# A change to a kernel

A Trainium2 kernel in raw Bass. Each change is traced through the code before it is run; then its result is given, and at the end why.

## The inputs

From the reference program:

~~~python
kernel_name = 'mk_recurrent_d2_jaxref_r8_34a7ce'
~~~

The reference program's inputs, by name, type and shape:

~~~text
L0_attn_x: float32 [4, 1024, 128]
L0_attn_k1: float32 [16, 128]
L0_attn_k2: float32 [16, 128]
L0_attn_k3: float32 [16, 128]
L0_attn_a1: float32 [16, 64, 1]
L0_attn_a2: float32 [16, 64, 1]
L0_attn_b1: float32 [16, 64, 1]
L0_attn_b2: float32 [16, 64, 1]
L0_attn_c: float32 [16, 64, 1]
L0_attn_value_weight: float32 [16, 128, 64]
L0_attn_output_weight: float32 [16, 128, 64]
L0_ffn_norm_w: float32 [128]
L0_ffn_w_macro: float32 [4, 128]
L0_ffn_w_micro: float32 [4, 2, 128]
L0_ffn_w1: float32 [8, 256, 128]
L0_ffn_w2: float32 [8, 128, 256]
L1_attn_rby: float32 [3]
L1_attn_Wq: float32 [128, 128]
L1_attn_bq: float32 [128]
L1_attn_Wk: float32 [128, 128]
L1_attn_bk: float32 [128]
L1_attn_Wv: float32 [128, 128]
L1_attn_bv: float32 [128]
L1_attn_Wo: float32 [128, 128]
L1_attn_bo: float32 [128]
L1_attn_ln_gamma: float32 [128]
L1_attn_ln_beta: float32 [128]
L1_ffn_wqkv: float32 [2, 128, 1536]
L1_ffn_q_scale: float32 [2, 64]
L1_ffn_k_scale: float32 [2, 64]
L1_ffn_wo: float32 [2, 512, 128]
L1_ffn_ln_g: float32 [2, 128]
L1_ffn_ln_b: float32 [2, 128]
L1_ffn_w1: float32 [2, 128, 682]
L1_ffn_b1: float32 [2, 682]
L1_ffn_w2: float32 [2, 341, 128]
L1_ffn_b2: float32 [2, 128]
~~~

## The kernel

This version passes the check below. Parts that the changes do not touch are left out, as marked.

~~~python
from contextlib import ExitStack
import numpy as np
import concourse.bass as bass
from concourse import mybir
from concourse.alu_op_type import AluOpType as ALU
ACT = mybir.ActivationFunctionType
F32 = mybir.dt.float32
BF16 = mybir.dt.bfloat16
I32 = mybir.dt.int32
AX = mybir.AxisListType.X
B, N, W = 4, 1024, 128
P = 128
T = N // P
HALF = 512
# ... lines 15 to 17 left out
CH = HA // P
E, F = 8, 256
NG, EPG = 4, 2
LOOPS = 2
# ... lines 22 to 30 stand in the diff
DEPTH = 2
HC = [(c, min(P, HID - c)) for c in range(0, HID, P)]
KEYS = 2 * WIN
TWO_PI = 2.0 * np.pi
# ... lines 35 to 39 left out
def build(nc, d, out):
    with ExitStack() as ctx:
        def sb(name, shape, dt=F32):
            return ctx.enter_context(nc.sbuf_tensor(name, shape, dt))
        def sem(name):
            return ctx.enter_context(nc.semaphore(name))
        PS = ctx.enter_context(nc.psum_tensor("PS", [P, 8, HALF], F32))
        def pair(i):
            return PS[:, i:i + 2, :].rearrange("p a n -> p (a n)")
# ... lines 49 to 51 left out
        ident, upper, last_row, ones = res["ident"], res["upper"], res["last_row"], res["ones"]
# ... lines 53 to 64 left out
        x_in = sb("x_in", [P, T, W])
        xf = sb("xf", [P, T, W])
        s_at = sb("s_at", [P, T, W])
        zz = sb("zz", [P, T, W])
        x1 = sb("x1", [P, T, W])
# ... lines 70 to 72 left out
        xa, s1 = s_at, zz
# ... lines 74 to 83 left out
        def take(shape, dt=F32, at=None):
            n = int(np.prod(shape))
            words = n if dt == F32 else (n + 1) // 2
            if at is None:
                at = used[0]
                used[0] += words
            assert at + words <= 22528, (shape, at, words)
            v = arena[:, at:at + words]
            if dt == BF16:
                v = v.bitcast(BF16)
            names = " ".join(f"d{i}" for i in range(len(shape)))
            return v.rearrange(f"p ({names}) -> p {names}", **{f"d{i}": s for i, s in enumerate(shape)})
        nrow = take([N])
        u_a = take([2, N])
        u_k = take([2, N])
        sinb = take([2, N])
        ang = take([T, W // 2])
        ang_k = take([T, W // 2])
# ... lines 102 to 107 stand in the diff
        rsum = take([T, H0])
        alpha = take([T, H0])
        den0 = take([T, H0])
# ... lines 111 to 118 left out
        hs = take([4, N])
# ... lines 120 to 129 left out
        sw = take([T])
        um = take([T, NG])
        ue = take([T, NG])
# ... lines 133 to 140 stand in the diff
        at = pb_at
        qkf = take([2, N], F32, at); at += 2 * N
        qkr = take([2, N], F32, at); at += 2 * N
        qk3 = take([2, 3, N], BF16, at)
# ... lines 145 to 167 stand in the diff
        vl = take([T, INNER])
        vz = take([T, INNER])
        ssq = take([T, 2 * HL])
# ... lines 171 to 175 left out
        after = used[0]
        pl = take([3, 2, 4, KEYS])
        pt = take([2, 2, 4, P])
        olT = x_in[:].rearrange("p (q c) n -> p q c n", c=4)
        part = [take([2 * INNER], F32, after + i * 2 * INNER) for i in range(4)]
        hT = take([N], F32, after + 4 * 2 * INNER)
        flat = [v[:].rearrange("p t w -> p (t w)") for v in (tmp, x_in, s_at, tmp2)]
        qk_a = part[0:2] + flat[0:2]
        qk_b = flat[2:4]
        qk_sq = part[2:4]
        used[0] = 4 * (WIN + N)
        gl = take([2, N])
# ... lines 188 to 194 stand in the diff
        cleared dve_step act_step arrive""".split()
# ... lines 196 to 202 stand in the diff
                n[0] += 1
# ... lines 204 to 211 stand in the diff
            eng.drain().then_inc(S["arrive"], 1)
            eng.wait_ge(go, b + 1)
        block = ctx.enter_context(nc.Block())
        @block.sync
        def _(sp):
            for name, _, _ in RESIDENT:
                sp.dma_start(res[name][:], d[name]).then_inc(S0["w_loaded"], 16)
# ... lines 219 to 224 stand in the diff
            with sp.Fori(0, B) as b:
                x_next = d["x"][bass.ds(b + 1, 1)].rearrange("a (t p) w -> p (a t) w", p=P)
                ob_ = out[bass.ds(b, 1)].rearrange("a (t p) w -> p (a t) w", p=P)
# ... lines 228 to 287 stand in the diff
                sp.wait_ge(S["xf"], (2 * DEPTH - 1) * T)
                sp.dma_start(x_in[:], x_next).then_inc(x_loaded, 16)
                sp.wait_ge(S["obuf"], 1)
                sp.dma_start(ob_, tmp2[:]).then_inc(out_done, 16)
                sp.wait_ge(S["arrive"], ENGINES)
                for n in names:
                    if n not in l0_names:
                        sp.sem_clear(S[n])
                sp.sem_inc(go, 1)
                sp.wait_ge(out_done, b * 16 + 16)
                sp.sem_inc(S["out_gone"], 1)
            sp.wait_ge(x_loaded, 16 * (B + 1))
        @block.gpsimd
        def _(pool):
            with pool.Fori(0, B) as b:
                for t in range(T):
# ... lines 304 to 309 stand in the diff
                        if l * E + e:
# ... lines 311 to 338 stand in the diff
                        if t < T:
                            v = qk_a[u % 4]
                            pool.wait_ge(S["rotb"], u + 1)
# ... lines 342 to 355 left out
                    pool.wait_ge(S["xf"], (2 * l + 1) * T)
                    pool.wait_ge(S["hT"], 4 * l + 4)
                    pool.tensor_tensor(tmp2[:], xf[:], bc(res["b2f"][:, l], [P, T, W], 1), ALU.add)\
# ... lines 359 to 361 left out
        def _(act):
            act.wait_ge(S0["dve0"], 1)
            for i in range(2):
                for c in range(CH):
                    n = i * CH + c
                    act.wait_ge(S0["u_ready"], n + 1)
                    if n >= 2:
                        act.wait_ge(S0["p_ps"], n - 1)
                    act.activation(sinb[:, n % 2], u_a[:, n % 2], ACT.Sin, scale=6.283185).then_inc(S0["sn"], 1)
            act.wait_ge(S0["u_ready"], 2 * CH + 1)
            act.activation(pe_tok.rearrange("p t (f s) -> p t f s", s=2)[:, :, :, 0], ang, ACT.Sin)\
                .then_inc(S0["act0"], 1)
            act.activation(pe_tok.rearrange("p t (f s) -> p t f s", s=2)[:, :, :, 1], ang_k, ACT.Sin)\
                .then_inc(S0["act0"], 1)
            act.wait_ge(S0["p_read2"], 1)
            act.activation(p2e[:], p2s, ACT.Exp).then_inc(S0["act0"], 1)
            act.wait_ge(S0["act0"], 3)
            with act.Fori(0, B) as b:
                link = stepper(act, S["act_step"])
                for i in range(2):
                    act.wait_ge(S["xnT_ps"], 4 * i + 4)
                    act.copy(xT[:, i * HALF:i * HALF + HALF], PS[:, 6 + i, :]).then_inc(S["xnT"], 1)
                act.wait_ge(S["clipped"], 1)
                act.activation(ex, cl, ACT.Exp).then_inc(S["ex"], 1)
                for t in range(T):
# ... lines 387 to 389 left out
                    act.copy(csb[:, t % 2], pair(4 + 2 * (t % 2))).then_inc(S["csb"], 1)
                for t in range(T):
# ... lines 392 to 394 left out
                    act.copy(oT[:, t % 2].rearrange("p c n -> p (c n)"), pair(2 * (t % 2))).then_inc(S["oT"], 1)
# ... lines 396 to 399 left out
                for l in range(LOOPS):
# ... lines 401 to 405 left out
                    act.activation(re, re, ACT.Exp).then_inc(S["rt_ex"], 1)
                    for c in range(FC):
# ... lines 408 to 411 left out
                        act.activation(hs[:, c % 4], pair(2 * (c % 2)), ACT.Silu).then_inc(S["hs"], 1)
                act.wait_ge(S["z"], LOOPS * E)
                act.activation(tmp[:], zz[:], ACT.Silu).then_inc(S["g0"], 1)
                for i in range(2):
                    act.wait_ge(S["xaT_ps"], 4 * i + 4)
                    act.copy(xT[:, i * HALF:i * HALF + HALF], PS[:, i, :]).then_inc(S["xaT"], 1)
                for qk in range(2):
                    act.wait_ge(S["q_ps" if qk == 0 else "k_ps"], 1)
                    if qk == 0:
                        act.activation(qkf[:, 0], pair(2), ACT.Identity, bias=bqc, scale=cq).then_inc(S["qkf"], 1)
                    else:
                        act.activation(qkf[:, 1], pair(4), ACT.Identity, bias=res["bk"][:, 0:1]).then_inc(S["qkf"], 1)
                for qk in range(2):
                    act.wait_ge(S["qkf"], qk + 1)
                    act.copy(qk3[:, qk, 0], qkf[:, qk]).then_inc(S["bf1"], 1)
                for qk in range(2):
# ... lines 428 to 452 stand in the diff
                            k, tt = u - 4, t - 4
                            act.wait_ge(S["kq_ps"], 2 * k + 1)
                            act.copy(qT[:, :, P * tt:P * tt + P], PS[:, 6, :].rearrange("p (c n) -> p c n", c=4))\
                                .then_inc(S["kq"], 1)
                            act.wait_ge(S["kq_ps"], 2 * k + 2)
                            act.copy(kT[:, :, WIN + P * tt:WIN + P * tt + P],
                                     PS[:, 7, :].rearrange("p (c n) -> p c n", c=4)).then_inc(S["kq"], 1)
                        if t < T:
# ... lines 461 to 463 left out
                            act.activation(qk_sq[u % 2], pair(2 * (t % 2)), ACT.Square).then_inc(S["sq"], 1)
                            act.copy(vl[:, t], PS[:, 4 + t % 2, :]).then_inc(S["vl"], 1)
# ... lines 466 to 469 left out
                    for u in range(T + 4):
# ... lines 471 to 489 left out
                        if 3 <= u <= T + 2:
# ... lines 491 to 494 left out
                            act.copy(olT[:, q % 2], PS[:, 6, :].rearrange("p (c n) -> p c n", c=4))\
                                .then_inc(S["olT"], 1)
                    for i in range(2):
                        act.wait_ge(S["hT_ps"], 16 * l + 8 + 4 * i + 4)
                        act.activation(xT[:, i * HALF:i * HALF + HALF], PS[:, 1 + i, :], ACT.Identity,
                                       bias=res["ln_b"][:, l:l + 1], scale=res["ln_g"][:, l:l + 1])\
                            .then_inc(S["hT"], 1)
                    for i, (c, m) in enumerate(HC):
# ... lines 503 to 507 left out
                                       bias=res["b1g"][0:m, l * 3 + i:l * 3 + i + 1]).then_inc(S["gl"], 1)
                act.wait_ge(S["xf"], 2 * T * DEPTH)
                act.activation(tmp[:], xf[:], ACT.Silu).then_inc(S["gfin"], 1)
# ... lines 511 to 520 stand in the diff
                ins.then_inc(S0["dve0"], 1)
                dve.wait_ge(S0["dve0"], k0[0])
            link(dve.tensor_copy(identb[:], ident[:]))
# ... lines 524 to 526 left out
            for i in range(2):
                for c in range(CH):
                    n = i * CH + c
                    if n >= 2:
                        dve.wait_ge(S0["sn"], n - 1)
                    a, o = pa[:, 2 * i, c:c + 1], pa[:, 2 * i + 1, c:c + 1]
                    link(dve.tensor_scalar(u_a[:, n % 2], nrow, a, o, ALU.mult, ALU.add))
                    link(dve.tensor_scalar(u_k[:, n % 2], u_a[:, n % 2], MAGIC, MAGIC, ALU.add, ALU.subtract))
                    dve.tensor_tensor(u_a[:, n % 2], u_a[:, n % 2], u_k[:, n % 2], ALU.subtract)\
                        .then_inc(S0["u_ready"], 1)
# ... lines 537 to 549 left out
            dve.tensor_scalar(ang_k, ang_k, float(np.pi / 2), None, ALU.add).then_inc(S0["u_ready"], 1)
# ... lines 551 to 571 left out
            dve.wait_ge(S0["p_ps"], 2 * CH)
            link(dve.tensor_copy(p1.rearrange("p t h -> p (t h)"), PS[:, 0, 0:T * H0]))
            dve.tensor_scalar(p2s.rearrange("p t h -> p (t h)"), PS[:, 1, 0:T * H0], 20.0, -20.0, ALU.min, ALU.max)\
                .then_inc(S0["p_read2"], 1)
            dve.wait_ge(S0["act0"], 3)
# ... lines 577 to 604 left out
            with dve.Fori(0, B) as b:
# ... lines 606 to 647 left out
                for l in range(LOOPS):
# ... lines 649 to 683 left out
                    link(dve.tensor_tensor(cmp2, cmp2, bc(res["before"][:], sq4, 1), ALU.mult))
# ... lines 685 to 699 left out
                    link(dve.tensor_tensor(comb[:, :, :, 1], selw, comb[:, :, :, 0], ALU.subtract))
                    for e in range(E):
# ... lines 702 to 705 left out
                        dve.tensor_tensor(ym[:, e % 2], pair(4 + 2 * (e % 2)).rearrange("p (t w) -> p t w", w=W),
# ... lines 707 to 710 left out
                    dve.tensor_tensor(zz[:], zz[:], ym[:, (E - 1) % 2], ALU.add).then_inc(S["z"], 1)
                dve.wait_ge(S["g0"], 1)
                link(dve.tensor_tensor(tmp[:], tmp[:], s_at[:], ALU.mult))
                dve.tensor_tensor(x1[:], x_in[:], tmp[:], ALU.add).then_inc(S["x1"], 1)
                dve.wait_ge(S["x1"], 1)
                layer_norm(x1, xn2, 1e-5, "xn2")
                dve.wait_ge(S["xn2"], T)
                dve.tensor_tensor(xa[:], xn2[:], pe_tok[:], ALU.add).then_inc(S["xa"], 1)
                for qk in range(2):
                    dve.wait_ge(S["bf1"], qk + 1)
# ... lines 721 to 727 stand in the diff
                        .then_inc(S["vaug"], 1)
# ... lines 729 to 757 stand in the diff
                        dve.wait_ge(S["hT_ps"], 16 * l + 4 * i + 4)
                        n = HALF - i
                        dve.tensor_copy(hT[64:P, HALF * i + 1:HALF * i + 1 + n], PS[64:P, 1 + i, 0:n])\
                            .then_inc(S["hT_late"], 1)
                shifted_half(0)
                dve.wait_ge(S["on_moved"], 128 * NGRP)
# ... lines 764 to 767 left out
                link(dve.tensor_tensor(tmp.rearrange("p t w -> p (t w)"), pair(6), xa.rearrange("p t w -> p (t w)"),
# ... lines 769 to 771 left out
                for l in range(DEPTH):
                    xs = xn2 if l == 0 else xf
# ... lines 774 to 793 left out
                    for t in range(T + 1):
# ... lines 795 to 797 left out
                        if t >= 1:
                            k = t - 1
                            dve.wait_ge(S["sq"], u)
                            dve.tensor_reduce(ssq[:, k], qk_sq[(u - 1) % 2].rearrange("p (h c) -> p h c", c=DL),
                                              AX, ALU.add).then_inc(S["ssq"], 1)
# ... lines 803 to 812 left out
                    def late_half(t):
                        dve.wait_ge(S["sh_ps"], l * T + t + 1)
                        dve.tensor_copy(tmp[:, t, 64:W], PS[:, 7, W:W + 64]).then_inc(S["hcp_v"], 1)
                        dve.wait_ge(S["xf"], 2 * T * l + t + 1)
                        dve.tensor_copy(tmp[:, t, 0:64], xf[:, t, 0:64]).then_inc(S["hcp_v"], 1)
# ... lines 818 to 820 left out
                    for u in range(T + 5):
# ... lines 822 to 837 left out
                        if u >= 5:
# ... lines 839 to 842 left out
                            dve.tensor_tensor(xf[:, t], xs[:, t], PS[:, 7, 0:W], ALU.add).then_inc(S["xf"], 1)
# ... lines 844 to 863 left out
                    for i in range(2):
# ... lines 865 to 867 left out
                        dve.tensor_tensor(o, v, PS[:, 7 if i == 0 else 0, :], ALU.add).then_inc(S["xf"], T // 2)
                    dve.wait_ge(S["xf"], 2 * T * (l + 1))
# ... lines 870 to 872 left out
                dve.tensor_tensor(tmp2[:], tmp[:], x1[:], ALU.add).then_inc(S["obuf"], 1)
                meet(dve, b)
        @block.tensor
        def _(pe):
            def mm(o, w, v, start=True, stop=True, **kw):
                return pe.matmul(o, w, v, start=start, stop=stop, **kw)
            pe.wait_ge(S0["w_loaded"], 16 * len(RESIDENT))
            for i in range(2):
                for c in range(CH):
                    n = i * CH + c
                    pe.wait_ge(S0["sn"], n + 1)
# ... lines 884 to 886 left out
                    ins.then_inc(S0["p_ps"], 1)
            pe.wait_ge(S0["p_read2"], 1)
# ... lines 889 to 894 left out
            with pe.Fori(0, B) as b:
# ... lines 896 to 912 left out
                mm(PS[:, 5, 0:T * H0], ones[:], rsum, start=False).then_inc(S["den_ps"], 1)
# ... lines 914 to 950 left out
                for l in range(LOOPS):
# ... lines 952 to 966 left out
                    def down(e):
# ... lines 968 to 973 left out
                        for t in range(T):
                            for i in range(2):
                                c = 2 * e + i
                                ins = mm(PS[:, 4 + 2 * (e % 2) + t // 4, W * (t % 4):W * (t % 4) + W],
# ... lines 978 to 986 left out
                pe.wait_ge(S["xa"], 1)
                transposes(xa, 0, None, "xaT_ps")
                pe.wait_ge(S["xaT"], 2)
                for i in range(2):
                    ins = mm(PS[:, 2 + i, :], res["wq"][:], xT[:, HALF * i:HALF * i + HALF])
                ins.then_inc(S["q_ps"], 1)
                for i in range(2):
                    ins = mm(PS[:, 4 + i, :], res["wk"][:], xT[:, HALF * i:HALF * i + HALF])
                ins.then_inc(S["k_ps"], 1)
                for t in range(T):
                    ins = mm(PS[:, 6 + t // 4, W * (t % 4):W * (t % 4) + W], xT[:, P * t:P * t + P], res["wv"][:])
# ... lines 998 to 1049 stand in the diff
                    for t in range(T):
                        ins = mm(PS[:, 6 + t // 4, W * (t % 4):W * (t % 4) + W], o_t[:, P * t:P * t + P], res["wo1"][:])
                    ins.then_inc(S["op_ps"], 1)
                for l in range(DEPTH):
                    xs = xn2 if l == 0 else xf
                    def shifted(t):
                        o = PS[:, 7, W:W + 64]
                        ins = mm(o, shift[:], xf[:, t, 64:W], stop=(t == 0))
                        if t:
                            ins = mm(o, shift_in[:], xf[:, t - 1, 64:W], start=False)
                        ins.then_inc(S["sh_ps"], 1)
                    if l:
                        pe.wait_ge(S["xf"], 2 * T * l)
                    else:
                        pe.wait_ge(S["xn2"], T)
                    transposes(xs, 1, None, "hT_ps")
# ... lines 1066 to 1072 stand in the diff
                            pe.wait_ge(S["vl"], u - 1)
                        w = res["wqkv"][:, l]
                        for i, bank in enumerate((2 * (t % 2), 2 * (t % 2) + 1, 4 + t % 2)):
                            ins = mm(PS[:, bank, :], hT[:, P * t:P * t + P], w[:, HALF * i:HALF * i + HALF])
                        ins.then_inc(S["qkv_ps"], 1)
                    def kq(t):
                        u = l * T + t
                        for i in range(2):
# ... lines 1081 to 1083 left out
                            for c in range(4):
                                ins = pe.transpose(PS[:, 6 + i, P * c:P * c + P],
                                                   qk_a[u % 4][:, HALF * i + P * c:HALF * i + P * c + P], ident[:])
                            ins.then_inc(S["kq_ps"], 1)
                    def scores(t):
# ... lines 1089 to 1091 left out
                        for r in range(2):
                            for b2 in range(2):
                                mm(PS[64 * b2:64 * b2 + 64, 2 * (n % 2) + r, :].rearrange("p (c k) -> p c k", k=KEYS),
                                   identb[64 * r:64 * r + 64, 64 * r:64 * r + 64],
                                   bc(band[64 * r:64 * r + 64, 0 if t == 0 else 1, b2], [64, 4, KEYS], 1), stop=False,
                                   tile_position=(64 * r, 64 * b2))
                        for c in range(4):
                            for r in range(2):
                                rows = slice(64 * r, 64 * r + 64)
# ... lines 1101 to 1119 left out
                    for u in range(T + 5):
# ... lines 1121 to 1148 left out
                        if 4 <= u <= T + 3:
# ... lines 1150 to 1152 left out
                            pe.wait_ge(S["xf"], 2 * T * l + t)
# ... lines 1154 to 1161 left out
                    pe.wait_ge(S["xf"], (2 * l + 1) * T)
# ... lines 1163 to 1166 left out
                    def second(k):
                        pe.wait_ge(S["hg"], 3 * l + k + 1)
                        c, m = HC[k]
                        for t in range(T):
                            ins = mm(PS[:, 7 if t < 4 else 0, W * (t % 4):W * (t % 4) + W], hg[0:m, k, P * t:P * t + P],
                                     res["wf2"][0:m, l, k], start=(k == 0 and t % 4 == 0), stop=(k == 2),
                                     skip_group_check=True)
# ... lines 1174 to 1237 left out
def layouts(i):
    f = np.float32
    def rows(v):
# ... lines 1241 to 1268 left out
    r["qk_scale"] = rows(np.stack([qs, np.roll(qs, DL // 2, -1)], 2))
# ... lines 1270 to 1275 left out
    for n, lo in (("b1a", 0), ("b1g", HID)):
        v = np.zeros((DEPTH, 3 * P), f)
        v[:, :HID] = a["L1_ffn_b1"][:, lo:lo + HID]
        r[n] = v.reshape(DEPTH * 3, P).T
    r["b2f"] = rows(a["L1_ffn_b2"])
    return {k: np.ascontiguousarray(v) for k, v in r.items()}
def kernel(**inputs):
    import concourse.bacc as _bacc
    from concourse.bass_utils import run_bass_kernel_spmd as _run
    nc = _bacc.Bacc("TRN2", target_bir_lowering=False, num_devices=1)
    arrays, d = {}, {}
    for name, v in {**constants(), **layouts(inputs)}.items():
# ... lines 1288 to 1295 stand in the diff
    return r.results[0]["out_x"]
~~~

## The check

Each version is built for the chip and then run in the instruction-level simulator with its race detector on. The run must end, and the outputs must be finite and agree with the reference within bounds. A version can fail by a data race, a semaphore race, a deadlock, NaN or inf, wrong values, a read of memory that it has not written, or a refusal by the build. The simulator fills memory that was never written with NaN and refuses most reads of bytes that still belong to an earlier tile.

## Change 1, to the kernel above

~~~diff
--- before.py
+++ after.py
@@ -22,9 +22,15 @@
 FC = E * F // P
 H1, DK = 16, 8
 GH, NGRP = 4, 4
-PARTS_W = 8
-KM = 96
-MROW = 96
+PARTS_W = 6
+Q_STACK = (0, 0, 0, 1, 1, 2)
+K_STACK = ((0, 3), (3, 2), (5, 1))
+STACK = DK * 6
+PIECES_M = 2
+HALVES = 2 * NGRP
+UNITS = HALVES * T
+MPH = 32
+AHEAD = MPH + 12
 HL, DL, WIN = 8, 64, 64
 INNER = HL * DL
 HID = W * 4 * 2 // 3
@@ -102,6 +108,7 @@
         rot_src = take([T, 4, DL])
         p2s = take([T, H0])
         band_f = take([2, 2, KEYS])
+        one_f = take([2, N], BF16)
         used[0] = 0
         cl = take([T, 48])
         ex = take([T, 48])
@@ -133,8 +140,8 @@
         first = take([T, NG])
         comb = take([T, NG, EPG])
         used[0] = 0
-        QS = take([2, GH, N], BF16)
-        KS = take([2, GH, N], BF16)
+        QS = take([NGRP, 2, N], BF16)
+        KS = take([NGRP, 2, N], BF16)
         vaug = take([T, H1, 32])
         pb_at = used[0]
         pb = take([8, N])
@@ -145,23 +152,9 @@
         on = tmp[:].rearrange("p t w -> p (t w)")
         den_t = tmp2[:].rearrange("p t w -> p (t w)")
         o_t = xT[:]
-        mxp = take([2, GH, T, 2])
-        mneg = take([2, GH * T])
-        mrs = take([2, P])
-        msp = take([2, 3, P], BF16)
-        ks3 = take([2, N], BF16)
-        q3a, q3b, k3a = [v[:].rearrange("p t w -> p (t w)").bitcast(BF16).rearrange("p (h n) -> p h n", n=N)
-                         for v in (x_in, xf, zz)]
-        Q_PIECES = [[QS[:, 0]], [QS[:, 1]], [q3a, q3b]]
-        K_PIECES = [[KS[:, 0]], [KS[:, 1]], [k3a, ks3]]
-        def slot(g):
-            return g % 3
-        def stacked(pieces, g, j):
-            ps = pieces[slot(g)]
-            per = GH // len(ps)
-            return ps[j // per][:, j % per]
-        def row_loads(g):
-            return sum(len(Q_PIECES[slot(k)]) for k in range(g + 1))
+        mxp = take([2, GH, T // 2, 2])
+        mneg = take([2, MPH // 2])
+        msp = take([2, PIECES_M, P], BF16)
         used[0] = 0
         kT = take([4, WIN + N])
         qT = take([4, N])
@@ -188,7 +181,7 @@
         hg = take([3, N])
         names = """out_gone xnT_ps xnT lg clipped ex rs den_ps ab v_ps cv u cum_ps csb t1 o oT_ps oT s_ps s
         xr xrT_ps xrT rt rt_read rt_in rt_ex up_ps hs y ym z g0 x1 xn2
-        xa xaT_ps xaT q_ps k_ps v1_ps qkf bf1 r1 bf2 bf3 vaug scr_w qs_loaded0 qs_loaded1 qs_loaded2 qs_loaded3 mx_ps mx mneg mT_ps m_read msp m_scr m_row
+        xa xaT_ps xaT q_ps k_ps v1_ps qkf bf1 r1 bf2 bf3 vaug scr_w qs_loaded0 qs_loaded1 qs_loaded2 qs_loaded3 mx_ps mx mneg mT_ps msp m_scr m_row
         st_ps p pv on on_moved otn xab op_ps x2 s1
         sh_ps hcp_v hT_ps hT hT_late qkv_ps sq rotb rqe qkr kq_ps kq vl s_lps ml p_exp pn ssq ssq_ok rq0 rot vz pt_ps pt o_lps olT ol_ps xf
         ffn_tile g_ps a_ps gl hg y2_ps xb gfin obuf
@@ -196,7 +189,7 @@
         l0_names = names[1:names.index("x1")]
         S = {n: sem(n) for n in names}
         go, x_loaded, out_done, xn_tiles = sem("go"), sem("x_loaded"), sem("out_done"), sem("xn_tiles")
-        S0 = {n: sem(n) for n in "w_loaded k_loaded dve0 act0 u_ready sn p_ps p_read2".split()}
+        S0 = {n: sem(n) for n in "w_loaded k_loaded one_set one_w dve0 act0 u_ready sn p_ps p_read2".split()}
         def stepper(eng, s):
             n = [0]
             def link(ins):
@@ -204,8 +197,17 @@
                 ins.then_inc(s, 1)
                 eng.wait_ge(s, n[0])
             return link
-        def max_bank(g, n):
-            return n % 8 if g == 0 else 6 + n % 2
+        ring = []
+        for h in range(HALVES):
+            for n in range(MPH):
+                ring.append(("mx", h, n))
+                if n == 1 and 2 <= h:
+                    ring.append(("mT", h - 1, 0))
+            if h == 0 or h == HALVES - 1:
+                ring.append(("mT", h, 0))
+        ring_at = {v: i for i, v in enumerate(ring)}
+        def ring_bank(kind, h, n):
+            return 5 + ring_at[kind, h, n] % 3
         def bc(v, shape, axis):
             return v.unsqueeze(axis).broadcast_to(shape)
         def meet(eng, b):
@@ -219,6 +221,9 @@
             sp.dma_start(nrow, d["nrow"]).then_inc(S0["k_loaded"], 16)
             sp.dma_start(rot_src, d["rot_src"]).then_inc(S0["k_loaded"], 16)
             sp.dma_start(band_f, d["band"]).then_inc(S0["k_loaded"], 16)
+            sp.wait_ge(S0["one_set"], 1)
+            sp.dma_start(d["scr_1"], one_f[0:PIECES_M]).then_inc(S0["one_w"], 16)
+            sp.wait_ge(S0["one_w"], 16)
             scr_q, scr_k, scr_m = d["scr_q"], d["scr_k"], d["scr_m"]
             sp.dma_start(x_in[:], d["x"][0].rearrange("(t p) w -> p t w", p=P)).then_inc(x_loaded, 16)
             sp.sem_inc(S["out_gone"], 1)
@@ -228,60 +233,56 @@
                 for qk in range(2):
                     for i in range(3):
                         sp.wait_ge(S["bf%d" % (i + 1)], qk + 1)
-                        for k in range(i, 3 if qk == 0 else 5, 3):
-                            sp.dma_start((scr_k if qk else scr_q)[:, k], qk3[:, qk, i, :]).then_inc(S["scr_w"], 16)
+                        sp.dma_start((scr_k if qk else scr_q)[:, i], qk3[:, qk, i, :]).then_inc(S["scr_w"], 16)
                 sp.wait_ge(S["scr_w"], 16 * PARTS_W)
                 def load_group(g):
-                    if g >= 3:
-                        sp.wait_ge(S["on"], g - 2)
-                    for qk, pieces in ((0, Q_PIECES[slot(g)]), (1, K_PIECES[slot(g)])):
-                        per = GH // len(pieces)
-                        for n, dst in enumerate(pieces):
-                            h = GH * g + per * n
-                            for i in range(3):
-                                src = scr_k[h:h + per, i:i + 3] if qk else scr_q[h:h + per]
-                                v = src.rearrange("h i c n -> (i c) h n")
-                                sp.dma_start(dst[3 * DK * i:3 * DK * (i + 1)], v)\
+                    for r in range(2):
+                        heads_q = scr_q[GH * g:GH * g + GH].rearrange("(s r) i c n -> r i c s n", r=2)[r]
+                        heads_k = scr_k[GH * g:GH * g + GH].rearrange("(s r) i c n -> r i c s n", r=2)[r]
+                        for i, piece in enumerate(Q_STACK):
+                            sp.dma_start(QS[64 * r + DK * i:64 * r + DK * i + DK, g], heads_q[piece])\
+                                .then_inc(S["qs_loaded%d" % g], 16)
+                        i = 0
+                        for row, count in K_STACK:
+                            for piece in range(count):
+                                sp.dma_start(KS[64 * r + DK * i:64 * r + DK * i + DK, g], heads_k[piece])\
                                     .then_inc(S["qs_loaded%d" % g], 16)
-                def load_max(g):
-                    sp.wait_ge(S["msp"], g + 1)
-                    sp.dma_start(scr_m[g % 2].rearrange("i (r c) -> r i c", c=P), msp[0:GH * T, g % 2])\
+                                i += 1
+                        sp.dma_start(KS[64 * r + STACK:64 * r + STACK + PIECES_M, g],
+                                     d["scr_1"].rearrange("i (s n) -> i s n", n=N)).then_inc(S["qs_loaded%d" % g], 16)
+                def load_max(h):
+                    g, hq = h // 2, h % 2
+                    sp.wait_ge(S["msp"], h + 1)
+                    if h >= 2:
+                        sp.wait_ge(S["m_row"], 32 * h)
+                    sp.dma_start(scr_m[h % 2].rearrange("i (r c) -> r i c", c=P), msp[0:MPH // 2, h % 2])\
                         .then_inc(S["m_scr"], 16)
-                    sp.wait_ge(S["m_scr"], 16 * (g + 1))
-                    pieces = Q_PIECES[slot(g)]
-                    per = GH // len(pieces)
-                    for n, dst in enumerate(pieces):
-                        sp.dma_start(dst[MROW:MROW + 3],
-                                     scr_m[g % 2, :, per * N * n:per * N * (n + 1)].rearrange("i (h n) -> i h n", n=N))\
-                            .then_inc(S["m_row"], 16)
+                    sp.wait_ge(S["m_scr"], 16 * (h + 1))
+                    rows = scr_m[h % 2].rearrange("i (s r n) -> r i s n", r=2, n=HALF)
+                    for r in range(2):
+                        sp.dma_start(QS[64 * r + STACK:64 * r + STACK + PIECES_M, g, :, HALF * hq:HALF * hq + HALF],
+                                     rows[r]).then_inc(S["m_row"], 16)
                 def move_out(g):
-                    sp.wait_ge(S["on"], g + 1)
+                    sp.wait_ge(S["on"], 2 * g + 2)
                     for j in range(GH):
                         h = GH * g + j
                         sp.dma_start(o_t[DK * h:DK * h + DK], on[32 * j:32 * j + DK]).then_inc(S["on_moved"], 16)
                         sp.dma_start(den_t[DK * h:DK * h + DK], on[32 * j + DK:32 * j + 2 * DK])\
                             .then_inc(S["on_moved"], 16)
-                sp.wait_ge(S["cleared"], 3)
-                load_group(0)
-                load_group(1)
-                sp.wait_ge(S["cleared"], 10)
-                load_group(2)
-                load_max(0)
-                load_max(1)
-                move_out(0)
-                load_group(3)
-                load_max(2)
-                move_out(1)
-                load_max(3)
-                move_out(2)
-                move_out(3)
+                for g in range(NGRP):
+                    load_group(g)
+                for h in range(HALVES):
+                    load_max(h)
+                    if h >= 3 and h % 2 == 1:
+                        move_out((h - 3) // 2)
+                move_out(NGRP - 1)
                 for n in l0_names:
                     sp.sem_clear(S[n])
                 for l in range(DEPTH):
                     for t in range(T):
                         sp.wait_ge(S["vl"], l * T + t + 1)
                         if l == 0 and t == 0:
-                            sp.wait_ge(S["cleared"], 12)
+                            sp.wait_ge(S["cleared"], 3)
                         sp.dma_start(vz[0:64, t], vl[0:64, t]).then_inc(S["vz"], 16)
                         if t < T - 1:
                             sp.dma_start(vz[64:P, t + 1], vl[64:P, t]).then_inc(S["vz"], 16)
@@ -304,6 +305,8 @@
                     pool.wait_ge(S["t1"], t + 1)
                     pool.wait_ge(S["u"], t + 1)
                     pool.tensor_tensor(o_all[:, t], o_all[:, t], ub[:, t % 2], ALU.add).then_inc(S["o"], 1)
+                pool.wait_ge(S["s"], T)
+                pool.memset(vaug[:, :, :, DK:32], 1.0).then_inc(S["cleared"], 1)
                 for l in range(LOOPS):
                     for e in range(E - 1):
                         pool.wait_ge(S["ym"], l * E + e + 1)
@@ -311,28 +314,13 @@
                             pool.wait_ge(S["z"], l * E + e)
                         src = xn if l == 0 and e == 0 else zz
                         pool.tensor_tensor(zz[:], src[:], ym[:, e % 2], ALU.add).then_inc(S["z"], 1)
-                pool.wait_ge(S["x1"], 1)
-                pool.memset(QS[64:P], 0.0).then_inc(S["cleared"], 1)
-                pool.wait_ge(S["cleared"], 1)
-                pool.memset(KS[64:96], 0.0).then_inc(S["cleared"], 1)
-                pool.wait_ge(S["cleared"], 2)
-                pool.memset(KS[96:P], 1.0).then_inc(S["cleared"], 1)
-                pool.wait_ge(S["cleared"], 3)
-                pool.memset(vaug[:, :, :, DK:32], 1.0).then_inc(S["cleared"], 1)
-                pool.wait_ge(S["cleared"], 4)
-                cleared = 4
-                for v, lo, hi, value in ((q3a, 64, P, 0.0), (q3b, 64, P, 0.0), (k3a, 64, 96, 0.0), (k3a, 96, P, 1.0),
-                                         (ks3, 64, 96, 0.0), (ks3, 96, P, 1.0)):
-                    pool.memset(v[lo:hi], value).then_inc(S["cleared"], 1)
-                    cleared += 1
-                    pool.wait_ge(S["cleared"], cleared)
                 pool.wait_ge(S["xaT_ps"], T)
                 pool.tensor_tensor(xa[:], xa[:], bc(res["bo"][:], [P, T, W], 1), ALU.add).then_inc(S["xab"], 1)
-                pool.wait_ge(S["on"], NGRP)
+                pool.wait_ge(S["on"], HALVES)
                 pool.memset(kT[:, :, 0:WIN], 0.0).then_inc(S["cleared"], 1)
-                pool.wait_ge(S["cleared"], 11)
+                pool.wait_ge(S["cleared"], 2)
                 pool.memset(vz[64:P, 0], 0.0).then_inc(S["cleared"], 1)
-                pool.wait_ge(S["cleared"], 12)
+                pool.wait_ge(S["cleared"], 3)
                 for l in range(DEPTH):
                     for t in range(T + 2):
                         u = l * T + t
@@ -428,25 +416,25 @@
                     act.wait_ge(S["r1"], qk + 1)
                     act.copy(qk3[:, qk, 1], qkr[:, qk]).then_inc(S["bf2"], 1)
                 act.wait_ge(S["scr_w"], 16 * PARTS_W)
-                for q in range(NGRP * T + 1):
-                    for n in range(GH * q, GH * (q + 1)):
-                        if q < NGRP * T:
-                            act.wait_ge(S["st_ps"], n + 1)
-                            if n >= 8:
-                                act.wait_ge(S["pv"], n // GH - 1)
-                            act.activation(pb[:, n % 8], pair(2 * (n % 2)), ACT.Exp).then_inc(S["p"], 1)
-                    if q and q % T == 0:
-                        g = q // T - 1
-                        act.wait_ge(S["pv"], q)
-                        if g:
+                for n in range(2 * UNITS + 3):
+                    if n < 2 * UNITS:
+                        act.wait_ge(S["st_ps"], n + 1)
+                        if n >= 8:
+                            act.wait_ge(S["pv"], n // 2 - 3)
+                        act.activation(pb[:, n % 8], pair(2 * (n % 2)), ACT.Exp).then_inc(S["p"], 1)
+                    if n >= 16 and n % 16 == 2:
+                        h = n // 16 - 1
+                        g, hq = h // 2, h % 2
+                        act.wait_ge(S["pv"], T * (h + 1))
+                        if g and hq == 0:
                             act.wait_ge(S["on_moved"], 128 * g)
-                        act.copy(on, pair(4)).then_inc(S["on"], 1)
+                        act.copy(on[:, HALF * hq:HALF * hq + HALF], PS[:, 4, :]).then_inc(S["on"], 1)
                 for l in range(DEPTH):
                     for i in range(2):
                         act.wait_ge(S["hT_ps"], 16 * l + 4 * i + 4)
                         act.copy(hT[0:64, i * HALF:i * HALF + HALF], PS[0:64, 1 + i, :]).then_inc(S["hT"], 1)
                     if l == 0:
-                        act.wait_ge(S["cleared"], 12)
+                        act.wait_ge(S["cleared"], 3)
                     for t in range(T + 4):
                         u = l * T + t
                         if t >= 4:
@@ -511,10 +499,12 @@
                 meet(act, b)
         @block.vector
         def _(dve):
+            dve.memset(one_f, 1.0).then_inc(S0["one_set"], 1)
             dve.memset(sc[:], 0.0).then_inc(S0["dve0"], 1)
             dve.wait_ge(S0["dve0"], 1)
             dve.wait_ge(S0["w_loaded"], 16 * len(RESIDENT))
             dve.wait_ge(S0["k_loaded"], 48)
+            dve.wait_ge(S0["one_w"], 16)
             k0 = [1]
             def link(ins):
                 k0[0] += 1
@@ -721,7 +711,7 @@
                     dve.tensor_tensor(qkr[:, qk], qkf[:, qk], qk3[:, qk, 0], ALU.subtract).then_inc(S["r1"], 1)
                 for i in range(2):
                     dve.wait_ge(S["v1_ps"], 1)
-                    dve.wait_ge(S["cleared"], 4)
+                    dve.wait_ge(S["cleared"], 1)
                     dve.tensor_tensor(vaug[:, 4 * i:4 * i + 4, :, 0:DK],
                                       PS[:, 6 + i, :].rearrange("p (t h c) -> p t h c", t=4, c=DK),
                                       bc(res["bv"].rearrange("p (h c) -> p h c", c=DK), [P, 4, H1, DK], 1), ALU.add)\
@@ -729,29 +719,31 @@
                 for qk in range(2):
                     dve.wait_ge(S["bf2"], qk + 1)
                     dve.tensor_tensor(qk3[:, qk, 2], qkr[:, qk], qk3[:, qk, 1], ALU.subtract).then_inc(S["bf3"], 1)
-                for g in range(NGRP):
-                    for n in range(GH * T * 2):
-                        j, t, hf = n // (2 * T), n // 2 % T, n % 2
-                        dve.wait_ge(S["mx_ps"], g * 64 + n + 1)
-                        dve.tensor_reduce(mxp[:, g % 2, j, t, hf:hf + 1], PS[:, max_bank(g, n), :], AX, ALU.max)\
+                def max_rows(h):
+                    rows = slice(0, MPH // 2)
+                    dve.wait_ge(S["mT_ps"], h + 1)
+                    if h >= 2:
+                        dve.wait_ge(S["m_scr"], 16 * (h - 1))
+                    m_ps = PS[rows, ring_bank("mT", h, 0), 0:P]
+                    link(dve.tensor_copy(msp[rows, h % 2, 0], m_ps))
+                    dve.tensor_tensor(msp[rows, h % 2, 1], m_ps, msp[rows, h % 2, 0], ALU.subtract)\
+                        .then_inc(S["msp"], 1)
+                for h in range(HALVES):
+                    for n in range(MPH):
+                        t, j, hf = n // 8, n // 2 % 4, n % 2
+                        dve.wait_ge(S["mx_ps"], h * MPH + n + 1)
+                        dve.tensor_reduce(mxp[:, h % 2, j, t, hf:hf + 1], PS[:, ring_bank("mx", h, n), :], AX, ALU.max)\
                             .then_inc(S["mx"], 1)
-                    dve.wait_ge(S["mx"], (g + 1) * 64)
-                    link(dve.tensor_reduce(mneg[:, g % 2], mxp[:, g % 2].rearrange("p j t f -> p (j t) f"),
+                        if n == 4 and h >= 2:
+                            max_rows(h - 1)
+                    dve.wait_ge(S["mx"], (h + 1) * MPH)
+                    link(dve.tensor_reduce(mneg[:, h % 2], mxp[:, h % 2].rearrange("p j t f -> p (j t) f"),
                                            AX, ALU.max))
-                    dve.tensor_scalar(mneg[:, g % 2], mneg[:, g % 2], -1.0, None, ALU.mult).then_inc(S["mneg"], 1)
-                    dve.wait_ge(S["mT_ps"], g + 1)
-                    if g >= 2:
-                        dve.wait_ge(S["m_scr"], 16 * (g - 1))
-                    rows = slice(0, GH * T)
-                    dve.tensor_copy(mrs[rows, 0], PS[rows, 6, 0:P]).then_inc(S["m_read"], 1)
-                    dve.wait_ge(S["m_read"], g + 1)
-                    link(dve.tensor_copy(msp[rows, g % 2, 0], mrs[rows, 0]))
-                    link(dve.tensor_tensor(mrs[rows, 1], mrs[rows, 0], msp[rows, g % 2, 0], ALU.subtract))
-                    link(dve.tensor_copy(msp[rows, g % 2, 1], mrs[rows, 1]))
-                    dve.tensor_tensor(msp[rows, g % 2, 2], mrs[rows, 1], msp[rows, g % 2, 1], ALU.subtract)\
-                        .then_inc(S["msp"], 1)
-                dve.wait_ge(S["msp"], NGRP)
-                dve.wait_ge(S["on"], NGRP)
+                    dve.tensor_scalar(mneg[:, h % 2], mneg[:, h % 2], -1.0, None, ALU.mult).then_inc(S["mneg"], 1)
+                    if h == 0 or h == HALVES - 1:
+                        max_rows(h)
+                dve.wait_ge(S["msp"], HALVES)
+                dve.wait_ge(S["on"], HALVES)
                 def shifted_half(l):
                     dve.memset(hT[64:P, 0:1], 0.0).then_inc(S["hT_late"], 1)
                     for i in range(2):
@@ -998,52 +990,64 @@
                 ins.then_inc(S["v1_ps"], 1)
                 pe.wait_ge(S["vaug"], 2)
                 pe.wait_ge(S["qkf"], 2)
+                def ring_free(i):
+                    if i >= 3:
+                        kind, h, n = ring[i - 3]
+                        if kind == "mx":
+                            pe.wait_ge(S["mx"], MPH * h + n + 1)
+                        else:
+                            pe.wait_ge(S["msp"], h + 1)
                 def maxima(lo, hi):
-                    for m in range(lo, hi):
-                        g, n = m // 64, m % 64
-                        j, t, hf = n // (2 * T), n // 2 % T, n % 2
-                        if n == 0:
-                            pe.wait_ge(S["qs_loaded%d" % g], 16 * 6 * len(Q_PIECES[slot(g)]))
-                            if g:
-                                pe.wait_ge(S["m_read"], g)
-                        if n >= (2 if g else 8):
-                            pe.wait_ge(S["mx"], m - (1 if g else 7))
-                        mm(PS[:, max_bank(g, n), :], stacked(Q_PIECES, g, j)[0:KM, P * t:P * t + P],
-                           stacked(K_PIECES, g, j)[0:KM, HALF * hf:HALF * hf + HALF]).then_inc(S["mx_ps"], 1)
-                        if n == 63:
-                            pe.wait_ge(S["mx"], m + 1)
-                            pe.wait_ge(S["mneg"], g + 1)
-                            pe.transpose(PS[0:GH * T, 6, 0:P], mneg[:, g % 2], ident[:]).then_inc(S["mT_ps"], 1)
-                ahead = 64 + 12
-                maxima(0, ahead)
-                for q in range(NGRP * T + 1):
-                    if q < NGRP * T and q % T == 0:
-                        pe.wait_ge(S["m_row"], 16 * row_loads(q // T))
-                    for j in range(GH):
-                        n = GH * q + j
-                        if q < NGRP * T:
-                            g, kt = q // T, q % T
-                            m = ahead + 2 * n
-                            maxima(min(m, 64 * NGRP), min(m + 1, 64 * NGRP))
-                            if n >= 2:
-                                pe.wait_ge(S["p"], n - 1)
-                            for i in range(2):
-                                ins = mm(PS[:, 2 * (n % 2) + i, :], stacked(K_PIECES, g, j)[:, P * kt:P * kt + P],
-                                         stacked(Q_PIECES, g, j)[:, HALF * i:HALF * i + HALF])
-                            ins.then_inc(S["st_ps"], 1)
-                            maxima(min(m + 1, 64 * NGRP), min(m + 2, 64 * NGRP))
-                        if q and j % 2 == 1:
-                            g, k, i = (q - 1) // T, (q - 1) % T, j // 2
-                            if i == 0:
-                                pe.wait_ge(S["p"], GH * q)
-                            if k == 0 and g:
-                                pe.wait_ge(S["on"], g)
-                            for h in range(GH):
-                                ins = mm(PS[32 * h:32 * h + 32, 4 + i, :], vaug[:, k, GH * g + h],
-                                         pb[:, (GH * (q - 1) + h) % 8, HALF * i:HALF * i + HALF],
-                                         start=(k == 0), stop=(k == T - 1), tile_position=(0, 32 * h))
-                            if i == 1:
-                                ins.then_inc(S["pv"], 1)
+                    for m in range(lo, min(hi, MPH * HALVES)):
+                        h, n = m // MPH, m % MPH
+                        g, hq = h // 2, h % 2
+                        t, j, hf = n // 8, n // 2 % 4, n % 2
+                        if n == 0 and hq == 0:
+                            pe.wait_ge(S["qs_loaded%d" % g], 16 * 2 * (6 + 6 + 1))
+                        ring_free(ring_at["mx", h, n])
+                        rows = slice(64 * (j % 2), 64 * (j % 2) + STACK)
+                        q0 = HALF * hq + P * t
+                        mm(PS[:, ring_bank("mx", h, n), :], QS[rows, g, j // 2, q0:q0 + P],
+                           KS[rows, g, j // 2, HALF * hf:HALF * hf + HALF], tile_position=(64 * (j % 2), 0))\
+                            .then_inc(S["mx_ps"], 1)
+                        for k in (h - 1, h):
+                            if ring_at.get(("mT", k, 0)) == ring_at["mx", h, n] + 1:
+                                ring_free(ring_at["mT", k, 0])
+                                pe.wait_ge(S["mneg"], k + 1)
+                                pe.transpose(PS[0:MPH // 2, ring_bank("mT", k, 0), 0:P], mneg[:, k % 2], ident[:])\
+                                    .then_inc(S["mT_ps"], 1)
+                maxima(0, AHEAD)
+                for n in range(2 * UNITS + 3):
+                    if n < 2 * UNITS:
+                        u, st = n // 2, n % 2
+                        h, kt = u // T, u % T
+                        g, hq = h // 2, h % 2
+                        maxima(AHEAD + 2 * n, AHEAD + 2 * n + 1)
+                        if n % 16 == 0:
+                            pe.wait_ge(S["m_row"], 32 * (h + 1))
+                        if n >= 2:
+                            pe.wait_ge(S["p"], n - 1)
+                        for r in range(2):
+                            rows = slice(64 * r, 64 * r + STACK + PIECES_M)
+                            ins = mm(PS[:, 2 * (n % 2) + r, :], KS[rows, g, st, P * kt:P * kt + P],
+                                     QS[rows, g, st, HALF * hq:HALF * hq + HALF], tile_position=(64 * r, 0))
+                        ins.then_inc(S["st_ps"], 1)
+                        maxima(AHEAD + 2 * n + 1, AHEAD + 2 * n + 2)
+                    if n >= 3:
+                        u, i = (n - 3) // 2, (n - 3) % 2
+                        h, k = u // T, u % T
+                        if i == 0:
+                            pe.wait_ge(S["p"], 2 * u + 2)
+                        if k == 0 and i == 0 and h:
+                            pe.wait_ge(S["on"], h)
+                        for j in range(GH):
+                            c = HALF * (j % 2) + HALF // 2 * i
+                            ins = mm(PS[32 * j:32 * j + 32, 4, HALF // 2 * i:HALF // 2 * i + HALF // 2],
+                                     vaug[:, k, GH * (h // 2) + j], pb[:, (2 * u + j // 2) % 8, c:c + HALF // 2],
+                                     start=(k == 0 and i == 0), stop=(k == T - 1), tile_position=(0, 32 * j),
+                                     skip_group_check=True)
+                        if i == 1:
+                            ins.then_inc(S["pv"], 1)
                 pe.wait_ge(S["p"], NGRP * T * GH)
                 def out_products():
                     pe.wait_ge(S["otn"], 1)
@@ -1066,7 +1070,7 @@
                     pe.wait_ge(S["hT"], 4 * l + 2)
                     pe.wait_ge(S["hT_late"], 3 * l + 3)
                     if l == 0:
-                        pe.wait_ge(S["on"], NGRP)
+                        pe.wait_ge(S["on"], HALVES)
                     def qkv(t):
                         u = l * T + t
                         if t >= 2:
@@ -1288,8 +1292,9 @@
         arrays[f"in_{name}"] = v
         d[name] = nc.dram_tensor(f"in_{name}", v.shape, mybir.dt.from_np(v.dtype), kind="ExternalInput").ap()
     d["scr_q"] = nc.dram_tensor("scr_q", (H1, 3, DK, N), BF16, kind="Internal").ap()
-    d["scr_k"] = nc.dram_tensor("scr_k", (H1, 5, DK, N), BF16, kind="Internal").ap()
-    d["scr_m"] = nc.dram_tensor("scr_m", (2, 3, GH * N), BF16, kind="Internal").ap()
+    d["scr_k"] = nc.dram_tensor("scr_k", (H1, 3, DK, N), BF16, kind="Internal").ap()
+    d["scr_m"] = nc.dram_tensor("scr_m", (2, PIECES_M, GH * HALF), BF16, kind="Internal").ap()
+    d["scr_1"] = nc.dram_tensor("scr_1", (PIECES_M, 2 * N), BF16, kind="Internal").ap()
     out = nc.dram_tensor("out_x", (B, N, W), F32, kind="ExternalOutput").ap()
     build(nc, d, out)
     r = _run(nc, [arrays], core_ids=[0])
~~~

### Trace

1. The diff, hunk by hunk.
- Constants: stacked rows STACK = 48, PIECES_M = 2, HALVES = 8, UNITS = 64, MPH = 32, AHEAD = 44.
- `one_f`: two rows of N bf16 in the setup arena.
- QS, KS become [4, 2, N] bf16. The q3a, q3b, k3a and ks3 aliases of x_in, xf and zz go. mxp, mneg and msp are resized.
- Names: `m_read` goes; `one_set` and `one_w` come.
- `ring`: 256 "mx" and 8 "mT" entries over banks 5, 6, 7.
- Sync queue: `scr_1` store, group loads, `load_max` per half, `move_out`, and `cleared` counts of 3.
- Pool: the vaug memset moves earlier and other memsets go.
- Scalar: `pb` exp loop and `on` per half, from bank 4.
- Vector: `one_f` memset, `max_rows`, and maxima per half.
- Tensor: `ring_free`, `maxima`, scores in row tiles 0 and 64, PV into bank 4.
- DRAM: scr_k, scr_m and scr_1 shapes.

2. Arena. The old QS was 2·4·1024 bf16 = 4096 words; the new one is 4·2·1024 bf16 = 4096 words, and KS matches. `vaug` therefore keeps its offset. `one_f` adds 1024 words after `band_f`.

3. `one_f` ordering. The vector engine writes it with `.then_inc(S0["one_set"], 1)`, and the sync queue waits for 1 before storing. The store completes with `one_w` at 16, and both the sync queue and the vector engine wait for that. The DMA notes of the Trainium skill say that only the full 16 shows that all data has landed. The group loads of `scr_1` thus follow its store. The source is [2, 2, 1024] and the target [2, 2048], equal in elements; whether the builder wants equal dimensions is not shown.

4. Who writes the stacked rows? For r = 0, Q pieces fill rows 0..47 and K pieces 3 + 2 + 1 = 6 also fill 0..47; ones go to KS rows 48..49. Loads per group: 2·(6 + 6 + 1) = 26, and the tensor engine waits for `16 * 2 * (6 + 6 + 1)`. QS rows 48..49 come from `load_max`, two DMAs of 16 per half, and the wait is `32 * (h + 1)`. The maxima use only 48 rows, so they do not need the m rows. The counts agree.

5. Does the earlier vaug memset meet live data of the expert loop? It waits for `S["s"]` at T, and the vector engine waits for `cleared` at 1 before filling the head columns. The offsets of `hs` and its neighbours lie in omitted lines, so overlap with words 8192 onward cannot be settled. This stays open as a lesser doubt.

6. PV into bank 4. For each quadrant 32j, k = 0 and i = 0 carries start; i = 1 at k = 0 has no start and touches other columns. The PSUM notes say that a first matmul clears the bits of the whole bank in its quadrants, so columns 256..511 are overwritten on their first write. Later k accumulate. This gives the right sum, and `on` gates the reuse of the bank.

7. Ring indices by hand. For h = 0: mx(0,0..31) take 0..31, and mT(0) takes 32 through the line after the inner loop. For h = 1 there is no mT, as `2 <= h` fails: mx(1,0..31) take 33..64. For h = 2: mx(2,0) = 65, mx(2,1) = 66, mT(1) = 67, mx(2,2) = 68, mx(2,3) = 69, mx(2,4) = 70. Banks are 5 + i % 3: index 67 gives bank 6, and index 70 also gives bank 6.

8. First trips. The tensor engine runs `maxima(0, AHEAD)`, m = 0..43. After mx(0,31), mT(0) waits for `mneg` at 1; the vector engine gives that after 32 reductions, then runs `max_rows(0)`, which raises `msp` to 1. mx(1,2) at index 35 needs ring[32], which is mT(0): `msp >= 1`. It is met, so m = 0..43 passes.

9. Score loop up to h = 2. Trip n issues m = 44 + 2n and 45 + 2n. At n = 0 the `m_row` wait for 32 is met by `load_max(0)`, which needs only `msp` at 1. At n = 10, m = 64 and 65 are issued. After mx(2,1), mT(1) waits for `mneg` at 2, and the vector engine supplies it after its half 1 reductions. Trip n = 11 issues m = 66 and 67, at indices 68 and 69, whose ring predecessors 65 and 66 are mx entries. `mx_ps` then stands at 68.

10. Trip n = 12: m = 68 is mx(2,4), index 70. `ring_free(70)` finds ring[67] = mT(1) and runs `pe.wait_ge(S["msp"], h + 1)` with h = 1, so it waits for `msp >= 2` before issuing the matmul.

11. Which instruction brings `msp` to 2? Only `max_rows(1)`. At the end of half 1, `if h == 0 or h == HALVES - 1` is false, so it is called in half 2 by `if n == 4 and h >= 2: max_rows(h - 1)`. That line stands after the reduction of n = 4, which first runs `dve.wait_ge(S["mx_ps"], h * MPH + n + 1)` = 64 + 4 + 1 = 69.

12. Can `mx_ps` reach 69 otherwise? Only `maxima` increments it, once per mx matmul; the transpose increments `mT_ps`. The 69th increment is m = 68, the very matmul that step 10 holds back. So the tensor engine waits for `msp` 2, while the vector engine waits for `mx_ps` 69 ahead of the instructions that would raise `msp`. Each stream stands at its own wait, and no other engine increments either semaphore.

13. Does something break the cycle, such as another call or a clear? `l0_names` are cleared only after all moves and do not contain these names. The Scalar queue only consumes `st_ps`, and the sync queue stands in `load_max(1)` waiting for `msp` 2. Nothing frees it.

14. Weighing. The cycle at mx(2,4) occurs in the first batch on every schedule. The vaug placement in step 5 and the `one_f` dimensions in step 3 are only doubts resting on unseen lines. The forecast is a hang in the attention maxima of half 2.

Verdict before the run: it deadlocks (chance of passing: 3 in 100).

### Result

The version deadlocked.

~~~text
DeadlockException: Deadlock detected!
simulate(): machine quiescent with 54 timeline(s) still parked — deadlock:
  core 0 I-227: parked on SemWait { wait: SyncWait { sync_type: semaphore, id: 156, ant_name: Some("msp"), wait_mode: sem_ge_imm, wait_value: Some(2), wait_reg: None }, receive_overhead_ns: 0 }
  core 0 I-2563: parked on SemWait { wait: SyncWait { sync_type: semaphore, id: 152, ant_name: Some("mx_ps"), wait_mode: sem_ge_imm, wait_value: Some(69), wait_reg: None }, receive_overhead_ns: 7 }
  core 0 I-4808: parked on SemWait { wait: SyncWait { sync_type: semaphore, id: 156, ant_name: Some("msp"), wait_mode: sem_ge_imm, wait_value: Some(2), wait_reg: None }, receive_overhead_ns: 29 }
[cut]
~~~

## Trying a fix

Steps 10 to 12: I-4808 or I-227 is the matmul-side `msp` 2 wait, the other likely `load_max(1)`; I-2563 is the reduction's `mx_ps` 69. The print is cut. `max_rows(h - 1)` must run before n = 4; n = 3 keeps the ring.

~~~diff
--- before.py
+++ after.py
@@ -735,5 +735,5 @@
                         dve.tensor_reduce(mxp[:, h % 2, j, t, hf:hf + 1], PS[:, ring_bank("mx", h, n), :], AX, ALU.max)\
                             .then_inc(S["mx"], 1)
-                        if n == 4 and h >= 2:
+                        if n == 3 and h >= 2:
                             max_rows(h - 1)
                     dve.wait_ge(S["mx"], (h + 1) * MPH)
~~~

The reduction of n = 3 needs `mx_ps` 68, and indices 68 and 69 wait only for reductions, so `max_rows(1)` can raise `msp` to 2 before index 70 needs it. Every later half has the same spacing, and `max_rows` still runs in order. The patch adds no wait or space. The remaining risk is a fault that the hang hid: the early `vaug` memset over unseen arena tiles, or the accuracy of two maximum pieces. Chance of passing: 85 in 100.

The patched version passed the check.

The pass confirms the forecast's main claim. It does not prove the early `vaug` memset safe beyond this check, since lines that place the tiles near it are left out, and the patched version was not run on a chip. The patch cures the fault. "must run before n = 4" holds only for this ring: `n == 1` in it could become 2. "wait only for reductions" is too strong: index 69 also follows `pe.wait_ge(S["p"], n - 1)`.

## Why change 1 failed

The deciding rule comes from the code: the reader of a ring slot may not, before it frees the slot, wait for the product that needs that slot back. Before the change, the vector queue raised `m_read` before it waited for any of the next group's `mx_ps`.

A chip would be harmed too (not run): the waits are unsatisfiable in the program itself, a hang cause that the Trainium skill's page on debugging hangs lists.

The trace in hindsight. The trace's forecast was right, and steps 10 to 12 decided it. Step 1 wrongly counts `ks3` among the aliases of `x_in`, `xf` and `zz`: it was an arena tile of its own, `take([2, N], BF16)`. A side remark in step 13 is too narrow: the Scalar queue does not only consume `st_ps`, it also waits for `pv` and raises `p`; it raises neither `msp` nor `mx_ps`, so the cycle stands. Step 5 rested on left-out lines and step 3 on unshown builder behaviour. The version reached simulation, so the build accepted the `scr_1` store; the patched version keeps those lines and the early `vaug` memset, so the check objects to neither.

To carry over. When a change moves a ring slot's consumer later in its queue, or the slot's reuse earlier, compare the producer count that the consumer's queue waits for ahead of it with the first producer that reuses that slot: the consumer must be reachable before that one is issued.
